# A change to a kernel

A Trainium2 kernel in raw Bass. Each change is traced through the code before it is run; then its result is given, and at the end why.

## The inputs

From the reference program:

~~~python
kernel_name = 'mk_gps_d2_gnn_r8_0c73e1'
~~~

The reference program's inputs, by name, type and shape:

~~~text
x: float32 [6250, 256]
src: int32 [200000]
dst: int32 [200000]
L0_gnn_W: float32 [256, 64]
L0_gnn_b: float32 [64]
L0_gnn_a_src: float32 [4, 64]
L0_gnn_a_dst: float32 [4, 64]
L0_mix_w_qkv: float32 [768, 256, 5]
L0_mix_bn_gamma: float32 [768]
L0_mix_bn_beta: float32 [768]
L0_mix_w_dw: float32 [768, 1, 5]
L0_mix_w_pw: float32 [768, 32, 1]
L0_mix_w_res: float32 [256, 512, 1]
L0_mix_b_res: float32 [256]
L0_ffn_Wg: float32 [256, 8]
L0_ffn_bg: float32 [8]
L0_ffn_bias: float32 [8]
L0_ffn_W1: float32 [8, 256, 512]
L0_ffn_b1: float32 [8, 512]
L0_ffn_W2: float32 [8, 512, 256]
L0_ffn_b2: float32 [8, 256]
L1_gnn_W: float32 [256, 256]
L1_gnn_attn_fc: float32 [4, 128]
L1_gnn_ln_gamma: float32 [256]
L1_gnn_ln_beta: float32 [256]
L1_gnn_ffn_w: float32 [256, 256]
L1_gnn_ffn_b: float32 [256]
L1_mix_Wqkv: float32 [256, 768]
L1_mix_Wproj: float32 [256, 256]
L1_mix_bproj: float32 [256]
L1_mix_ln_g: float32 [256]
L1_mix_ln_b: float32 [256]
L1_mix_Wg1: float32 [256, 64]
L1_mix_bg1: float32 [64]
L1_mix_Wg2: float32 [64, 256]
L1_mix_bg2: float32 [256]
L1_ffn_Wr: float32 [256, 8]
L1_ffn_br: float32 [8]
L1_ffn_W1: float32 [8, 256, 256]
L1_ffn_b1: float32 [8, 256]
L1_ffn_g1: float32 [8, 256]
L1_ffn_be1: float32 [8, 256]
L1_ffn_m1: float32 [8, 256]
L1_ffn_v1: float32 [8, 256]
L1_ffn_W2: float32 [8, 256, 256]
L1_ffn_b2: float32 [8, 256]
L1_ffn_g2: float32 [8, 256]
L1_ffn_be2: float32 [8, 256]
L1_ffn_m2: float32 [8, 256]
L1_ffn_v2: float32 [8, 256]
L1_ffn_Wo: float32 [8, 256, 256]
L1_ffn_bo: float32 [8, 256]
~~~

## The kernel

This version passes the check below. Parts that the changes do not touch are left out, as marked.

~~~python
import itertools
import math
import numpy as np
import concourse.bass as bass
from concourse import mybir
from contextlib import ExitStack, contextmanager
F32 = mybir.dt.float32
BF16 = mybir.dt.bfloat16
I32 = mybir.dt.int32
U32 = mybir.dt.uint32
ALU = mybir.AluOpType
ACT = mybir.ActivationFunctionType
# ... lines 13 to 22 left out
KT = 8
STEP_RING = 4
SPREAD_RING = 2
PAIR_STEPS = -(-EJ // KT)
PAIRS = PAIR_STEPS * KT // 2
SINGLES = NT - 1
STEPS = PAIR_STEPS + SINGLES // KT
ENTRIES = PAIRS + SINGLES
TILES = STEPS * KT
SORTED = -(-EJ // P) * P
assert SINGLES % KT == 0 and PAIR_STEPS % STEP_RING == 0
# ... lines 34 to 46 left out
    def __init__(self, eng, sem, per=0, turn=None):
        self.eng, self.sem, self.n, self.per, self.turn = eng, sem, 0, per, turn
# ... lines 49 to 89 left out
    g.before = sb("before", [P, P])
# ... lines 91 to 134 left out
        def sem(name):
            return own.enter_context(semaphore(nc, name))
# ... lines 137 to 347 left out
def stage_sort(nc, g, x, src, dst, guest):
# ... lines 349 to 365 left out
    with stage(nc) as own:
        def sb(name, shape, dt=F32):
            return own.enter_context(nc.sbuf_tensor(name, shape, dt))
        def sem(name):
            return own.enter_context(semaphore(nc, name))
# ... lines 371 to 409 left out
        with nc.allow_non_contiguous_dma(reason="small columns"), nc.Block() as block:
            @block.sync
            def _(sp):
# ... lines 413 to 419 left out
                for c, (g0, g1) in enumerate(LISTS):
# ... lines 421 to 440 left out
            def _(act):
# ... lines 442 to 449 left out
                for n, (what, k, _) in enumerate(steps):
                    for h in range(2):
                        to = keys[now[h]]
                        for c, (g0, g1) in enumerate(CHUNKS[h]):
# ... lines 454 to 470 left out
                for c, (g0, g1) in enumerate(LISTS):
# ... lines 472 to 474 left out
                for c, (g0, g1) in enumerate(LISTS):
# ... lines 476 to 479 left out
            def _(pe):
                def turn(h, n, of):
                    pe.wait_ge(done[h], n + 1)
                    for c, (g0, g1) in enumerate(CHUNKS[h]):
# ... lines 484 to 488 left out
                for n, (what, k, _) in enumerate(steps):
# ... lines 490 to 521 left out
                for c, (g0, g1) in enumerate(LISTS):
# ... lines 523 to 528 left out
            def _(dve):
# ... lines 530 to 550 left out
                def exchange_both_ways(of, to, lo, hi, k, bit):
                    def part(t, d):
                        v = t[:, lo:hi].rearrange("p (h d m two l) -> p h d m two l", d=2, m=1 << (k - bit - 1), two=2, l=1 << bit)
                        return v[:, :, d, :, 0, :], v[:, :, d, :, 1, :]
                    for d in range(2):
                        (a0, a1), (b0, b1) = part(of, d), part(to, d)
# ... lines 557 to 592 left out
                def list_edges(lo, hi, key, part, down):
                    row, edge = part.bitcast(I32), key.bitcast(I32)
# ... lines 595 to 604 left out
                    link(nc.vector.scalar_tensor_tensor(part, loc, float(1 - P), loc, ALU.add, ALU.mult))
                    link(nc.vector.tensor_scalar(part, part, float(P), own_pad[:, 0:1], ALU.mult, ALU.min))
                    link(nc.vector.tensor_tensor(col, col, part, ALU.max))
# ... lines 608 to 633 left out
                link(nc.vector.tensor_scalar(cum[:, :], ps_a[:, 0:NT], -0.5, 0.5 * P * EJ, ALU.mult, ALU.add))
                dve.sem_inc(ends, 1)
                link(nc.vector.tensor_copy(start_i[:, :], cum[:, 0:SINGLES]))
                link(nc.vector.tensor_single_scalar(start_i[:, :], start_i[:, :], 7, ALU.logical_shift_right))
                nc.vector.tensor_copy(tile_of[:, :], start_i[:, :])
                link(nc.vector.tensor_single_scalar(odd_i[:, :], start_i[:, :], 1, ALU.bitwise_and))
                link(nc.vector.tensor_copy(odd[:, :], odd_i[:, :]))
                link(nc.vector.tensor_tensor(block_of[:, PAIRS:ENTRIES], single_no[:, :], odd[:, :], ALU.add))
                nc.vector.tensor_tensor(tile_hot[:, :, :], tile_of[:, :].unsqueeze(1).to_broadcast([P, GROUPS, SINGLES]),
                                        lane_of[:, :].unsqueeze(2).to_broadcast([P, GROUPS, SINGLES]), ALU.is_equal).then_inc(hot_made, 1)
                real_keys(G4, EJ)
                link(nc.vector.memset(keys[1][:, EJ:SORTED].bitcast(I32), LAST_KEY))
                sign_keys(G4, SORTED)
                runs_of_128(G4, SORTED)
                finish(1)
                for k in range(8, TOP + 1):
                    if k == TOP:
                        ready(0)
                        ready(1)
                        of, to = keys[now[0]], keys[1 - now[0]]
                        (l0, l1), (h0, h1) = SPANS
                        n = h1 - h0
                        nc.vector.tensor_tensor(to[:, l0:l0 + n], of[:, l0:l0 + n], of[:, h0:h1], ALU.min)
                        nc.vector.tensor_tensor(to[:, h0:h1], of[:, l0:l0 + n], of[:, h0:h1], ALU.max)
                        link(nc.vector.tensor_copy(to[:, l0 + n:l1], of[:, l0 + n:l1]))
                        now[0], now[1] = 1 - now[0], 1 - now[1]
                    for h in range(2):
                        if k < TOP:
                            ready(h)
                            merge(h, reversed(range(min(k - 7, 10))))
                        else:
                            merge(h, reversed(range(10)))
                    if k < TOP:
                        for h in range(2):
                            ready(h)
                            merge(h, reversed(range(7)))
                assert now[0] == now[1] and 2 * len(steps) == guest.LAST_SLOT
                link(nc.vector.tensor_scalar(own_pad[:, :], g.lane[:, :], float(NT * P), None, ALU.add))
                of, other = keys[now[0]], keys[1 - now[0]]
                list_edges(0, 2 * PAIRS, of[:, 0:2 * PAIRS], other[:, 0:2 * PAIRS], block_of[:, 0:PAIRS])
                dve.sem_inc(listed, 1)
                guest.moments(dve)
                dve.wait_ge(fetched, 1)
                link(nc.vector.tensor_copy(of[:, 2 * PAIRS:TILES], ps_t[:, 0:SINGLES]))
                list_edges(2 * PAIRS, TILES, of[:, 2 * PAIRS:TILES], other[:, 2 * PAIRS:TILES], None)
                dve.sem_inc(listed, 1)
def stage_aggregate(nc, g, tag, table, width, shared, rows, row_list, acc, top, guest):
    TURNS = -(-STEPS // STEP_RING)
    ENDING = STEPS - (TURNS - 1) * STEP_RING
    VW = width - 4
    PARTS = 3
    TOPPED = not shared
    SC = 12 if TOPPED else 8
    with stage(nc) as own:
        def sb(name, shape, dt=F32):
            return own.enter_context(nc.sbuf_tensor(name + tag, shape, dt))
        def sem(name):
            return own.enter_context(semaphore(nc, name + tag))
        got = sb("got", [P, STEP_RING, KT, width])
        st_idx = sb("st_idx", [P, STEP_RING, KT], I32)
        spread = sb("spread", [P, SPREAD_RING, KT * P], BF16)
        hot = sb("hot", [P, 2, KT, P])
        hot_t = sb("hot_t", [P, 2, KT, P], BF16)
        weighted = sb("weighted", [P, 2, KT, AW])
        z = sb("z", [P, KT, 4])
        z2 = sb("z2", [P, KT, 4])
        row_score = sb("row_score", [P, KT, SC])
        rest = weighted[:, 0, :, :].rearrange("p k c -> p (k c)")[:, 0:NTP * SC].rearrange("p (t c) -> p t c", c=SC)
        split = sb("score_split", [P, NTP, PARTS, SC], BF16)
        ps_s = own.enter_context(nc.psum_tensor("ps_score" + tag, [P, 512], F32))
        ps_g = own.enter_context(nc.psum_tensor("ps_sum" + tag, [P, 2, 512], F32))
        ps_w = own.enter_context(nc.psum_tensor("ps_weight" + tag, [P, 512], F32))
        weights = ps_w[:, 0:KT * 4].rearrange("p (k c) -> p k c", c=4)
        SP = PARTS * SC
        scores = ps_s[:, 0:KT * SP].rearrange("p (k a) -> p k a", a=SP)
        BEHIND = KT * SP
        count_to = ps_s[:, BEHIND:BEHIND + P]
        high, peak = (ps_s[:, BEHIND + P + k * KT * 4:BEHIND + P + (k + 1) * KT * 4].rearrange("p (k c) -> p k c", c=4) for k in range(2))
        idx_staged, hot_ready, hot_t_ready = sem("idx_staged"), sem("hot_ready"), sem("hot_t_ready")
        spread_in = [sem(f"spread_in{r}") for r in range(SPREAD_RING)]
# ... lines 714 to 720 stand in the diff
            _, values = nc.values_load_multi_w_load_instructions(
                g.pair_block[0:1, ds(pair, count)], engines=(engine,), min_val=0, max_val=NT - 1,
                skip_runtime_bounds_check_because="stage_sort bounds every block number by NT - 1 before it is listed")
            return values
        def later(turn, r, by):
            return turn + (r + by) // STEP_RING, (r + by) % STEP_RING
        def exists(last, r, by):
            return not last or r + by < ENDING
        def steps_of(last):
            return range(ENDING if last else STEP_RING)
        def entries(i):
            return KT // 2 if not isinstance(i, int) or i < PAIR_STEPS else KT
        def first_entry(i):
            if not isinstance(i, int) or i < PAIR_STEPS:
                return i * (KT // 2)
            return PAIRS + (i - PAIR_STEPS) * KT
        def low(i):
            return range(entries(i) // 2)
        def high_of(i):
            return range(entries(i) // 2, entries(i))
        def all_turns(eng, one_turn):
            guest.phase = "first"
            one_turn(0, True, False)
            for lo, hi, guest.phase in guest.spans:
                if hi - lo == 1:
                    one_turn(lo, False, False)
                else:
                    with eng.Fori(lo, hi) as turn:
                        one_turn(turn, False, False)
            guest.phase = "last"
            one_turn(TURNS - 1, False, True)
        @block.gpsimd
        def _(pool):
            def gather(turn, r, first):
                j = turn * STEP_RING + r
# ... lines 756 to 766 stand in the diff
                for r in range(STEP_RING):
                    gather(turn, r, False)
            for r in steps_of(True):
                gather(TURNS - 1, r, False)
        @block.sync
        def _(sp):
            def load(turn, r, first):
                i = turn * STEP_RING + r
                if not (first and r < SPREAD_RING):
                    sp.wait_ge(hot_t_ready, i - (SPREAD_RING - 1))
                sp.dma_start(spread[:, r % SPREAD_RING, :], row_list[ds(i, 1), :].to_broadcast([P, KT * P])).then_inc(spread_in[r % SPREAD_RING], 16)
            def one_turn(turn, first, last):
                for r in steps_of(last):
                    load(turn, r, first)
                    guest.load(sp, turn, r)
            all_turns(sp, one_turn)
        @block.scalar
        def _(act):
            def stage_idx(turn, r):
                nc.scalar.copy(st_idx[:, r, :], g.col_idx[:, ds((turn * STEP_RING + r) * KT, KT)]).then_inc(idx_staged, 1)
            def weigh(turn, r, first):
                i = turn * STEP_RING + r
                act.wait_ge(z_ready, i + 1)
                nc.scalar.activation(weights, z[:, :, :], ACT.Exp).then_inc(w_ready, 1)
                if not (first and r < 2):
                    act.wait_ge(summed, first_entry(i - 1))
                nc.scalar.activation(weighted[:, r % 2, :, 256:AW], z[:, :, :], ACT.Exp).then_inc(w_ready, 1)
            def one_turn(turn, first, last):
                for r in steps_of(last):
                    if not isinstance(turn, int) or (turn + 1) * STEP_RING + r < STEPS:
                        stage_idx(turn + 1, r)
                    if exists(last, r, 1):
                        t, q = later(turn, r, 1)
                        weigh(t, q, first and r + 1 < STEP_RING)
                    guest.scalar(act, turn, r)
            for r in range(STEP_RING):
                stage_idx(0, r)
            weigh(0, 0, True)
            all_turns(act, one_turn)
        @block.tensor
        def _(pe):
            def score(turn, r, first):
                i = turn * STEP_RING + r
                blocks = blocks_of(first_entry(i), entries(i), mybir.EngineType.PE)
                pe.wait_ge(hot_t_ready, i + 1)
                if not (first and r == 0):
                    pe.wait_ge(z_ready, i)
                for k in range(KT):
                    b = blocks[k * entries(i) // KT]
                    last = nc.tensor.matmul(scores[:, k, :], hot_t[:, r % 2, k, :],
                                            split[:, :, :, :].rearrange("p t a c -> p (t a c)")[:, ds(b * SP, SP)],
                                            start=True, stop=True)
                last.then_inc(scored, 1)
            def sum_up(turn, r, first, half):
                i = turn * STEP_RING + r
                if 0 in half:
                    pe.wait_ge(hot_ready, i + 1)
                    pe.wait_ge(scaled, i + 1)
                for p in half:
                    if not (first and r == 0 and p < 2):
                        pe.wait_ge(added, first_entry(i) + (p - 1))
                    n = KT // entries(i)
                    for k in range(n * p, n * p + n):
                        last = nc.tensor.matmul(ps_g[:, p % 2, 0:AW], hot[:, r % 2, k, :], weighted[:, r % 2, k, :],
                                                start=(k == n * p), stop=(k == n * p + n - 1))
                    last.then_inc(summed, 1)
            def one_turn(turn, first, last):
                for r in steps_of(last):
                    sum_up(turn, r, first, low(turn * STEP_RING + r))
                    if exists(last, r, 2):
                        t, q = later(turn, r, 2)
                        score(t, q, first and r + 2 < STEP_RING)
                    guest.tensor(pe, turn, r)
                    sum_up(turn, r, first, high_of(turn * STEP_RING + r))
            pe.wait_ge(parts_made, 1)
            score(0, 0, True)
            score(0, 1, True)
            all_turns(pe, one_turn)
        @block.vector
        def _(dve):
            def one_hot(turn, r, first):
                i = turn * STEP_RING + r
                if not (first and r == 0):
                    dve.wait_ge(scored, i + 1)
                nc.vector.tensor_tensor(hot[:, r % 2, :, :], count_to.unsqueeze(1).to_broadcast([P, KT, P]),
                                        g.row_loc[:, ds(i * KT, KT)].unsqueeze(2).to_broadcast([P, KT, P]),
                                        ALU.is_equal).then_inc(hot_ready, 1)
            def one_hot_t(turn, r):
                i = turn * STEP_RING + r
                dve.wait_ge(spread_in[r % SPREAD_RING], (turn * (STEP_RING // SPREAD_RING) + r // SPREAD_RING) * 16 + 16)
                nc.vector.tensor_scalar(hot_t[:, r % 2, :, :].rearrange("p k n -> p (k n)"), spread[:, r % SPREAD_RING, :],
                                        g.lane[:, 0:1], None, ALU.is_equal).then_inc(hot_t_ready, 1)
            def exponents(turn, r):
# ... lines 860 to 866 stand in the diff
                if TOPPED:
                    link(nc.vector.tensor_tensor(z2[:, :, :], d, row_score[:, :, 8:12], ALU.add))
                    link(nc.vector.tensor_tensor(peak, z2[:, :, :], peak, ALU.max))
                    nc.vector.tensor_tensor(high, d, row_score[:, :, 0:4], ALU.add).then_inc(chain, 1)
                    nc.vector.scalar_tensor_tensor(z2[:, :, :], d, 0.2, row_score[:, :, 4:8], ALU.mult, ALU.add).then_inc(chain, 1)
                    link.n = 5
                    link.wait()
                else:
                    nc.vector.tensor_tensor(high, d, row_score[:, :, 0:4], ALU.add)
                    link(nc.vector.scalar_tensor_tensor(z2[:, :, :], d, 0.2, row_score[:, :, 4:8], ALU.mult, ALU.add))
                nc.vector.tensor_tensor(z[:, :, :], z2[:, :, :], high, ALU.max).then_inc(z_ready, 1)
                link.end()
            def scale(turn, r):
                i = turn * STEP_RING + r
                dve.wait_ge(w_ready, i * 2 + 2)
                w = weights.unsqueeze(3).to_broadcast([P, KT, 4, 64])
                out = weighted[:, r % 2, :, 0:256].rearrange("p k (h d) -> p k h d", h=4)
                if shared:
                    v = got[:, r, :, 0:64].unsqueeze(2).to_broadcast([P, KT, 4, 64])
                else:
                    v = got[:, r, :, 0:256].rearrange("p k (h d) -> p k h d", h=4)
                nc.vector.tensor_tensor(out, v, w, ALU.mult).then_inc(scaled, 1)
            def add(turn, r, first, half, blocks):
                i = turn * STEP_RING + r
                for p, b in zip(half, blocks):
                    dve.wait_ge(summed, first_entry(i) + (p + 1))
                    if not (first and r == 0 and p == 0):
                        dve.wait_ge(added, first_entry(i) + p)
                    nc.vector.tensor_tensor(acc[:, ds(b * AW, AW)], acc[:, ds(b * AW, AW)], ps_g[:, p % 2, 0:AW],
                                            ALU.add).then_inc(added, 1)
            DVE = mybir.EngineType.DVE
            def one_turn(turn, first, last):
                for r in steps_of(last):
                    i = turn * STEP_RING + r
                    t, q = (turn, r - 1) if r else (turn - 1, STEP_RING - 1)
                    scale(turn, r)
                    if first and r == 0:
                        behind, blocks = 0, blocks_of(first_entry(i), len(low(i)), DVE)
                    else:
                        behind = len(high_of(i - 1))
                        blocks = blocks_of(first_entry(i) - behind, behind + len(low(i)), DVE)
                        add(t, q, first, high_of(i - 1), blocks[:behind])
                    guest.vector_first(dve, turn, r)
                    if exists(last, r, 1):
                        one_hot(*later(turn, r, 1), first and r + 1 < STEP_RING)
                    if exists(last, r, 2):
                        one_hot_t(*later(turn, r, 2))
                    if exists(last, r, 1):
                        exponents(*later(turn, r, 1))
                    add(turn, r, first, low(i), blocks[behind:])
                    guest.vector_then(dve, turn, r)
                if last:
                    half = high_of(STEPS - 1)
                    add(turn, ENDING - 1, False, half, blocks_of(first_entry(STEPS - 1) + half[0], len(half), DVE))
            def score_parts():
                link = Chain(dve, parted)
                of = rows[:, :].rearrange("p (t c) -> p t c", c=8)
                nc.vector.tensor_tensor(rest[:, :, 0:4], of[:, :, 0:4], of[:, :, 4:8], ALU.subtract)
                if TOPPED:
                    nc.vector.tensor_copy(rest[:, :, 8:12], of[:, :, 0:4])
                link(nc.vector.scalar_tensor_tensor(rest[:, :, 4:8], of[:, :, 0:4], 0.2, of[:, :, 4:8], ALU.mult, ALU.subtract))
                for part in range(PARTS):
                    link(nc.vector.tensor_copy(split[:, :, part, :], rest[:, :, :]))
                    if part < PARTS - 1:
                        link(nc.vector.tensor_tensor(rest[:, :, :], rest[:, :, :], split[:, :, part, :], ALU.subtract))
                dve.sem_inc(parts_made, 1)
            nc.vector.tensor_copy(count_to, g.iota_row[:, :]).then_inc(cleared, 1)
            nc.vector.memset(peak, -BIG).then_inc(cleared, 1)
            dve.wait_ge(cleared, 2)
            one_hot(0, 0, True)
            score_parts()
            one_hot_t(0, 0)
            one_hot_t(0, 1)
            nc.vector.memset(acc[:, :], 0.0).then_inc(cleared, 1)
            guest.prepare(dve)
            dve.wait_ge(cleared, 3)
            exponents(0, 0)
            all_turns(dve, one_turn)
            if TOPPED:
                nc.vector.tensor_copy(top[:, :, :], peak)
# ... lines 947 to 959 left out
    _, passes = nc.values_load_multi_w_load_instructions(g.passes[0:1, 0:1], min_val=1, max_val=MOST_PASSES)
# ... lines 961 to 965 left out
def stage_l0_close(nc, g, of, table, mix):
# ... lines 967 to 969 left out
    with stage(nc) as own:
        def sb(name, shape):
            return own.enter_context(nc.sbuf_tensor(name, shape, F32))
        def sem(name):
            return own.enter_context(semaphore(nc, name))
# ... lines 975 to 983 left out
        with nc.Block() as block:
# ... lines 985 to 1024 left out
            def _(dve):
# ... lines 1026 to 1036 left out
                for k in range(2):
                    for part, (at, width, of) in enumerate(((0, 512, ps_x), (512, 256, ps_r))):
                        dve.wait_ge(spread_made, 2 * k + part + 1)
# ... lines 1040 to 1071 left out
        def sem(name):
            return own.enter_context(semaphore(nc, name))
# ... lines 1074 to 1291 left out
        to, of = ((self.w1s[:, e * 2:e * 2 + 2, :], w1[e].rearrange("(c p) n -> p c n", p=P)),
                  (self.w2s[:, e * 4:e * 4 + 4, :], w2[e].rearrange("(c p) n -> p c n", p=P)),
                  (self.b1s[:, e, :], b1[e:e + 1, :].to_broadcast([P, WIDE_E])),
                  (self.b2s[:, e, :], b2[e:e + 1, :].to_broadcast([P, D])))[piece % 4]
        sp.dma_start(to, of).then_inc(self.weights_in, 16)
class TileOrder:
    def __init__(self, groups):
        ends = list(itertools.accumulate(groups))
        self.span = [(e - n, e) for n, e in zip(groups, ends)]
        self.of = [p for p, n in enumerate(groups) for _ in range(n)]
# ... lines 1302 to 1306 left out
    def starts(self, i):
        for p, (a, b) in enumerate(self.span):
# ... lines 1309 to 1311 left out
    def share(self, i, ahead, part):
# ... lines 1313 to 1316 left out
        n = max(1, b - a - 2) if part else b - a
# ... lines 1318 to 1328 left out
def stage_l0_out(nc, g, x, mix, acc, w, biases, comb, xn_rows):
# ... lines 1330 to 1333 left out
    with stage(nc) as own:
        def sb(name, shape, dt=F32):
            return own.enter_context(nc.sbuf_tensor(name + "_m", shape, dt))
        def sem(name):
            return own.enter_context(semaphore(nc, name + "_m"))
# ... lines 1339 to 1353 left out
        with nc.Block() as block:
# ... lines 1355 to 1437 left out
            def _(dve):
                link = Chain(dve, chain)
                def tell(s):
                    t = slice(s * SUP, (s + 1) * SUP)
                    part = a3[:, t, 0:D].rearrange("p t (h d) -> p t h d", h=4)
                    nc.vector.tensor_tensor(part, part, rden[:, t, :].unsqueeze(3).to_broadcast([P, SUP, 4, 64]), ALU.mult).then_inc(told, 1)
# ... lines 1444 to 1498 left out
def stage_route(nc, g, comb, inputs):
    with stage(nc) as own:
        def sb(name, shape, dt=F32):
            return own.enter_context(nc.sbuf_tensor(name, shape, dt))
        def sem(name):
            return own.enter_context(semaphore(nc, name))
# ... lines 1505 to 1538 left out
        with nc.Block() as block:
# ... lines 1540 to 1568 left out
            def _(dve):
# ... lines 1570 to 1617 left out
                for t in range(2 * NT):
# ... lines 1619 to 1622 left out
                    for v, value in enumerate((g.lane[:, 0:1], float(i + NTP * k + 1))):
# ... lines 1624 to 1641 left out
def stage_experts(nc, g, inputs, xn_rows, y_rows):
# ... lines 1643 to 1645 left out
    with stage(nc) as own:
        def sb(name, shape, dt=F32):
            return own.enter_context(nc.sbuf_tensor(name, shape, dt))
        def sem(name):
            return own.enter_context(semaphore(nc, name))
# ... lines 1651 to 1682 left out
        with nc.Block() as block:
            @block.gpsimd
            def _(pool):
                def get(j):
                    if j >= RING:
                        pool.wait_ge(x_turned, j - (RING - 1))
                    pool.nop(nofuse=True)
                    pool.indirect_dma_start(xin[:, j % RING, :], None, xn_rows,
                                            bass.IndirectOffsetOnAxis(ap=g.slot_row[:, j:j + 1], axis=0)).then_inc(loaded[j % RING], 16)
                def put(j):
                    pool.wait_ge(y_kept, j + 1)
                    pool.nop(nofuse=True)
# ... lines 1695 to 1832 left out
        def sem(name):
            return own.enter_context(semaphore(nc, name + "_e"))
# ... lines 1835 to 2109 left out
        def sem(name):
            return own.enter_context(semaphore(nc, name))
# ... lines 2112 to 2139 left out
    def out_tile(self, turn, r, behind=0):
# ... lines 2141 to 2300 left out
def stage_l1_tail(nc, g, acc, top, table, x_t, norm, w_r, b_r, comb, side):
# ... lines 2302 to 2305 left out
    with stage(nc) as own:
        def sb(name, shape, dt=F32):
            return own.enter_context(nc.sbuf_tensor(name + "_t", shape, dt))
        def sem(name):
            return own.enter_context(semaphore(nc, name + "_t"))
# ... lines 2311 to 2336 left out
        with nc.allow_non_contiguous_dma(reason="columns of weights"), nc.Block() as block:
# ... lines 2338 to 2385 left out
            def _(act):
# ... lines 2387 to 2399 left out
                for i in range(order.ticks):
                    if i >= 1 and order.chained(i - 1) is not None:
                        root(0, order.chained(i - 1))
                    for p, (a, b) in enumerate(order.span):
# ... lines 2404 to 2464 left out
            def _(dve):
                link = Chain(dve, chain)
                def tell(p):
                    a, b = order.span[p]
                    part = a3[:, a:b, 0:D].rearrange("p t (h d) -> p t h d", h=4)
                    nc.vector.tensor_tensor(part, part, ex[:, a:b, :].unsqueeze(3).to_broadcast([P, b - a, 4, 64]), ALU.mult).then_inc(told, 1)
# ... lines 2471 to 2511 left out
                for i in range(order.ticks + 1):
# ... lines 2513 to 2539 left out
                    for p, (a, b) in enumerate(order.span):
                        if i == b + 4:
                            factors(1, p)
class FfnInputs:
# ... lines 2544 to 2548 left out
        def sem(name):
            return own.enter_context(semaphore(nc, name))
# ... lines 2551 to 2560 left out
    def first(self, sp):
        self.load(sp, 0, 0)
        with self.nc.allow_non_contiguous_dma(reason="channel columns"):
            for layer, arrays in enumerate(self.bn):
                for k, a in enumerate(arrays):
# ... lines 2566 to 2568 left out
def stage_ffn(nc, g, turned, comb, inputs, out):
# ... lines 2570 to 2573 left out
    with stage(nc) as own:
        def sb(name, shape, dt=F32):
            return own.enter_context(nc.sbuf_tensor(name, shape, dt))
        def sem(name):
            return own.enter_context(semaphore(nc, name))
# ... lines 2579 to 2589 left out
        with nc.Block() as block:
# ... lines 2591 to 2604 left out
            def _(pe):
# ... lines 2606 to 2631 left out
                def expert(pair, par, final=False):
# ... lines 2633 to 2639 left out
                    pe.nop(nofuse=True)
                pe.wait_ge(w_in[0], 96)
                first_layer(0, 0, 0)
                pe.nop(nofuse=True)
# ... lines 2644 to 2649 left out
            def _(act):
# ... lines 2651 to 2654 left out
                def step(pair, par, s, first):
                    q = (pair * 2 + par) * SUPS + s
                    for l, h in enumerate((h1, h2)):
# ... lines 2658 to 2667 left out
                def own_columns(pair, par):
# ... lines 2669 to 2672 left out
                    act.nop(nofuse=True)
# ... lines 2674 to 2718 left out
def build_all(nc, A, out):
# ... lines 2720 to 2727 left out
    with ExitStack() as ctx:
        g = Space()
        g.row_list = nc.dram_tensor("row_list", [TILES // KT, KT * P], BF16).ap()
        stage_constants(nc, g, ctx)
        g.rows = ctx.enter_context(nc.sbuf_tensor("rows", [P, NTP * 8], F32))
        g.top = ctx.enter_context(nc.sbuf_tensor("top", [P, KT, 4], F32))
# ... lines 2734 to 2818 left out
~~~

## The check

Each version is built for the chip and then run in the instruction-level simulator with its race detector on. The run must end, and the outputs must be finite and agree with the reference within bounds. A version can fail by a data race, a semaphore race, a deadlock, NaN or inf, wrong values, a read of memory that it has not written, or a refusal by the build. The simulator fills memory that was never written with NaN and refuses most reads of bytes that still belong to an earlier tile. The race detector takes semaphore waits and drains, with what follows from them, as order. Queue order serves between TensorE's matmuls and transposes, except in the row-tile case below; on another engine it does not order a compute instruction's write after an earlier compute instruction's read, whatever the distance. It also counts as data races, when nothing orders them, two engines on one PSUM bank and 32-partition quadrant, reads included; two matmuls from different row tiles of one tiling mode into one bank and quadrant; and two Pool instructions in which different Q7 cores both read or both write the same 16 partitions, the cores being counted from each operand's start partition. A wait on an engine's compute instruction covers its earlier compute instructions. Most reads of SBUF or PSUM bytes last written under another tensor's name are refused, padding included.

## Change 1, to the kernel above

~~~diff
--- before.py
+++ after.py
@@ -714,7 +714,8 @@
         scored, z_ready, w_ready, scaled = sem("scored"), sem("z_ready"), sem("w_ready"), sem("scaled")
         summed, added, chain, cleared = sem("summed"), sem("added"), sem("z_chain"), sem("acc_cleared")
         parted, parts_made = sem("part_chain"), sem("score_parts")
-        gathered = [sem(f"gathered{r}") for r in range(STEP_RING)]
+        PARTS_IN = (range(0, KT // 2 - 1), range(KT // 2 - 1, KT - 1), range(KT - 1, KT))
+        gathered = [[sem(f"gathered{r}_{n}") for n in range(3)] for r in range(STEP_RING)]
         guest.enter(own)
         block = own.enter_context(nc.Block())
         def blocks_of(pair, count, engine):
@@ -756,11 +757,17 @@
                 pool.wait_ge(idx_staged, j + 1)
                 if not first:
                     pool.wait_ge(scaled, j - (STEP_RING - 1))
+                if not first or r > 0:
+                    t, q = (turn, r - 1) if r else (turn - 1, STEP_RING - 1)
+                    pool.wait_ge(gathered[q][1], t * (16 * (KT // 2)) + 16 * (KT // 2))
                 pool.nop(nofuse=True)
                 for k in range(KT):
+                    if k == KT // 2:
+                        pool.wait_ge(gathered[r][0], turn * (16 * (k - 1)) + 16 * (k - 1))
+                        pool.nop(nofuse=True)
                     pool.indirect_dma_start(got[:, r, k, :], None, table,
                                             bass.IndirectOffsetOnAxis(ap=st_idx[:, r, k:k + 1], axis=0))\
-                        .then_inc(gathered[r], 16)
+                        .then_inc(gathered[r][[k in part for part in PARTS_IN].index(True)], 16)
             for r in range(STEP_RING):
                 gather(0, r, True)
             with pool.Fori(1, TURNS - 1) as turn:
@@ -860,7 +867,8 @@
                 i = turn * STEP_RING + r
                 link = Chain(dve, chain, 5 if TOPPED else 2, i)
                 d = got[:, r, :, VW:width]
-                dve.wait_ge(gathered[r], turn * (16 * KT) + 16 * KT)
+                for n, part in enumerate(PARTS_IN):
+                    dve.wait_ge(gathered[r][n], turn * (16 * len(part)) + 16 * len(part))
                 if isinstance(i, int) and i == 0:
                     dve.wait_ge(scored, 1)
                 link(nc.vector.tensor_reduce(row_score[:, :, :], scores.rearrange("p k (a c) -> p k c a", a=PARTS), AX.X, ALU.add))
~~~

### Trace

1. Hunks in order.
 - Hunk 1: adds `PARTS_IN`, three ranges over the tile index k, and turns `gathered` from 4 semaphores into 4 lists of 3, named `gathered{r}_{n}` plus the tag.
 - Hunk 2 (Pool): `gather` gains a wait on `gathered[q][1]` of the previous step and a wait on `gathered[r][0]` at k == 4. Each indirect DMA now increments the part that holds its k.
 - Hunk 3 (DVE): `exponents` waits on all three parts instead of one count. No buffer, PSUM bank, shape or dtype changes.

2. Parts with KT = 8.
 - `range(0, KT // 2 - 1)` is 0,1,2; `range(KT // 2 - 1, KT - 1)` is 3,4,5,6; `range(KT - 1, KT)` is 7. They are disjoint and cover 0..7, so `.index(True)` always finds exactly one part.
 - Lengths are 3, 4 and 1, so each turn adds 48, 64 and 16 to the three semaphores of slot r.
 - The old total was 128, and 48 + 64 + 16 = 128. No DMA is dropped.

3. Are the constants of the Pool waits the full counts?
 - `pool.wait_ge(gathered[r][0], turn * (16 * (k - 1)) + 16 * (k - 1))` runs only at k = 4, so the factor is 16·3 = 48, which is part 0's length times 16.
 - `t * (16 * (KT // 2)) + 16 * (KT // 2)` uses 64, which is part 1's length times 16. Both agree with step 2.
 - The Trainium skill's DMA page states that an intermediate value does not tell which bytes have landed, and that only the full count does. Each wait here asks for the full sum of every increment issued so far on that semaphore, so no subset can meet it.

4. First trips on Pool.
 - j = 0: `first` is true and r = 0, so there is no previous-step wait. k = 0,1,2 go to part 0 and k = 3 to part 1. At k = 4 the wait is `gathered[0][0]` >= 48, from three DMAs already issued. Then k = 4,5,6 go to part 1 and k = 7 to part 2.
 - j = 1: t = 0, q = 0, and the wait is `gathered[0][1]` >= 64. The four DMAs k = 3..6 of step 0 are all issued before it.
 - Steps 2 and 3 are alike with q = 1 and 2.

5. A middle trip and the last.
 - turn = 1, r = 0: `(turn - 1, STEP_RING - 1)` gives t = 0, q = 3, and the wait is `gathered[3][1]` >= 64. Step 3 raised it to 64.
 - At k = 4 the wait is `gathered[0][0]` >= 48 + 48 = 96, and six part-0 DMAs have been issued by then: 96.
 - turn = 5, r = 2: the wait is `gathered[1][1]` >= 384, from six turns times 64. It can be met.
 - Last turn, T = TURNS - 1, r = 0: t = T - 1, q = 3, and the wait is 64·T. Turns 0..T-1 on slot 3 give 64·T. Later r up to ENDING - 1 use t = T, and their predecessor is issued in the same turn.
 - Each value is reachable from DMAs issued earlier in Pool order.

6. Could the new waits close a cycle with DVE?
 - At k = 4 Pool waits only on DMAs that have their descriptors and need no engine's later instruction. The same holds for the previous-step wait.
 - DVE's `exponents` for step j needs all eight DMAs of j. Pool issues k = 4..7 after part 0 of the same step, without waiting on anything DVE does for j.
 - The older wait `scaled >= j - (STEP_RING - 1)` needs step j - 4 scaled, which rests on DMAs of step j - 4, all issued. The wait graph goes only backward, so there is no deadlock.

7. Can a wait be met by a later turn's increments?
 - Waiters on `gathered[r][n]` for turn t are DVE (`exponents`) and, for n = 0 and 1, Pool.
 - The next increments on slot r come in `gather(t + 1, r)`, behind `pool.wait_ge(scaled, j - (STEP_RING - 1))`, which needs `scale` of step j - 4 complete.
 - On DVE `exponents` of that step precedes `scale` of it, and its three waits sit before that. So DVE's waits come before any new increment.
 - Pool's own waits precede the new increments in Pool's order: the k = 4 wait is in the same `gather`, and the `[q][1]` wait is in the next step's. No semaphore race is found.

8. Data coverage in `got`.
 - `exponents` waits n = 0,1,2 at `turn * 48 + 48`, `turn * 64 + 64` and `turn * 16 + 16`. At the first call, `exponents(0, 0)`, that is 48, 64, 16, so all eight columns of `got[:, 0]` have landed.
 - For r = 3, `later` gives turn + 1, slot 0, where the waits are 96, 128, 32 at turn 0. Slot 0 reaches these after its second gather.
 - `scale` reads `got` later on the same engine, behind these waits. The reuse of `got` and `st_idx` is ordered as before: Pool's `scaled` wait is unchanged, and DVE still learns of all eight DMAs before it scales.
 - ScalarE's rewrite of `st_idx` follows `z_ready`-gated work on printed lines that the change leaves alone. Earlier Pool completions only strengthen that.

9. Pool's form.
 - The added wait at k = 4 is followed by `pool.nop(nofuse=True)`, the same holder that precedes the loop, so an indirect DMA does not carry it. The previous-step wait stands before the existing nop.
 - Every wait is on the issuing sequencer, which is where the skill's DMA page says DMA waits belong.

10. Build limits.
 - Semaphores grow by 8. The printed stage then has 27 of its own: 3 + 2 + 4 + 4 + 2 + 12. The skill's overview gives 256 per core. The guest's share is in left-out lines, but 8 more is small beside that figure.
 - More register expressions stand in Pool's and DVE's `Fori` bodies: turn times 48, 64 and 16. They have the form of the old `turn * (16 * KT)`, and `turn - 1` is already used on DVE. Register exhaustion cannot be judged from the printed lines; nothing printed points to it.
 - No other printed line reads `gathered`, so no stale use of the old flat list is seen.

11. Weighing. No fault was found. The riskiest new access is Pool's `gathered[q][1]` wait across the turn boundary; `t, q = (turn, r - 1) if r else (turn - 1, STEP_RING - 1)` with the matching 64 per turn closes it. What remains is register or semaphore space in unseen lines. The forecast is that this version should pass.

Verdict before the run: it passes the check (chance of passing: 88 in 100).

### Result

The version passed the check. It also gave the right result on a Trainium2 chip.

## Why change 1 passed

A near version failed with a semaphore race:

~~~text
SemaphoreRace: Pool (I-3800) waits for semaphore $115 gathered0_0 >= 48, which can be met by Pool (I-3788) (incremented it to 16), Pool (I-3791) (incremented it to 32), Pool (I-3794) (incremented it to 48) and also by Pool (I-3791) (incremented it to 32), Pool (I-3794) (incremented it to 48), Pool (I-3797) (incremented it to 64): on hardware the wait may pass after either.
~~~

From that version to this one:

~~~diff
--- before.py
+++ after.py
@@ -715,5 +715,6 @@
         summed, added, chain, cleared = sem("summed"), sem("added"), sem("z_chain"), sem("acc_cleared")
         parted, parts_made = sem("part_chain"), sem("score_parts")
-        gathered = [sem(f"gathered{r}") for r in range(STEP_RING)]
+        PARTS_IN = (range(0, KT // 2 - 1), range(KT // 2 - 1, KT - 1), range(KT - 1, KT))
+        gathered = [[sem(f"gathered{r}_{n}") for n in range(3)] for r in range(STEP_RING)]
         guest.enter(own)
         block = own.enter_context(nc.Block())
@@ -759,12 +760,13 @@
                 if not first or r > 0:
                     t, q = (turn, r - 1) if r else (turn - 1, STEP_RING - 1)
-                    pool.wait_ge(gathered[q], t * (16 * KT) + 16 * (KT - 1))
+                    pool.wait_ge(gathered[q][1], t * (16 * (KT // 2)) + 16 * (KT // 2))
                 pool.nop(nofuse=True)
                 for k in range(KT):
                     if k == KT // 2:
-                        pool.wait_ge(gathered[r], turn * (16 * KT) + 16 * (k - 1))
+                        pool.wait_ge(gathered[r][0], turn * (16 * (k - 1)) + 16 * (k - 1))
+                        pool.nop(nofuse=True)
                     pool.indirect_dma_start(got[:, r, k, :], None, table,
                                             bass.IndirectOffsetOnAxis(ap=st_idx[:, r, k:k + 1], axis=0))\
-                        .then_inc(gathered[r], 16)
+                        .then_inc(gathered[r][[k in part for part in PARTS_IN].index(True)], 16)
             for r in range(STEP_RING):
                 gather(0, r, True)
@@ -866,5 +868,6 @@
                 link = Chain(dve, chain, 5 if TOPPED else 2, i)
                 d = got[:, r, :, VW:width]
-                dve.wait_ge(gathered[r], turn * (16 * KT) + 16 * KT)
+                for n, part in enumerate(PARTS_IN):
+                    dve.wait_ge(gathered[r][n], turn * (16 * len(part)) + 16 * len(part))
                 if isinstance(i, int) and i == 0:
                     dve.wait_ge(scored, 1)
~~~

The place most easily broken is Pool's wait in the middle of a `gather`, with four DMAs already issued and only the first three to be awaited. In the near version all eight incremented one `gathered[r]`. Its message shows the fault: Pool I-3800 waits for 48, while I-3788, I-3791, I-3794 and I-3797 could bring it to 64. Any three of the four sum to 48, so the wait does not say which DMAs have landed. The printed name `gathered0_0` is likely slot 0 plus a tag.

Here `PARTS_IN` gives k = 0, 1, 2 a semaphore of their own. When the wait for `turn * (16 * (k - 1)) + 16 * (k - 1)` stands at k = 4, exactly 48 per turn has been issued on `gathered[r][0]`, so only the full set meets it. k = 3 counts elsewhere. Likewise `gathered[q][1]` holds k = 3..6, 64 per turn, and k = 7 counts apart; the near version asked there for 112 of 128, likely the same fault, not reported in its message.

The message says that on hardware the wait may pass after either set, and the Trainium skill's page on DMA gives the rule: DMA completions are not ordered, and only a full count tells what landed. `exponents` waits for all three parts, and `pool.wait_ge(scaled, j - (STEP_RING - 1))` keeps the next turn's increments behind those waits.

The trace in hindsight. The forecast was right. Step 3 decided it: each Pool wait asks for everything issued so far on its semaphore, with 3·16 = 48 and 4·16 = 64. Step 7 closed the other side, increments of a later turn, through the `scaled` wait. The recount of 48 + 64 + 16 = 128, of 96, 128 and 32 in the second turn, of 384 at turn 5 and of 27 semaphores agrees. Step 10 left semaphore and register space open, because the guest's share is not printed; the accepted build settles it.

To carry over. When a wait is added for some of the DMAs already issued, check that each increment on its semaphore that the wait does not count is ordered after the wait or after the increments it counts; otherwise the wait may be met by another set, as in the near version, and giving that subset its own semaphore, with the data's reader waiting for every part, is one cure.
